# A change to a kernel

A Trainium2 kernel in raw Bass. Each change is traced through the code before it is run; then its result is given, and at the end why.

## The inputs

From the reference program:

~~~python
kernel_name = 'mk_decoder_postln_d1_seqx_r4_ec7d72'
~~~

The reference program's inputs, by name, type and shape:

~~~text
x: float32 [16, 256, 512]
ctx_2048: float32 [16, 256, 512]
L0_attn_Wq: float32 [512, 512]
L0_attn_bq: float32 [512]
L0_attn_Bq: float32 [16, 512]
L0_attn_Aq: float32 [512, 16]
L0_attn_Wk: float32 [512, 512]
L0_attn_bk: float32 [512]
L0_attn_Bk: float32 [16, 512]
L0_attn_Ak: float32 [512, 16]
L0_attn_Wv: float32 [512, 512]
L0_attn_bv: float32 [512]
L0_attn_Bv: float32 [16, 512]
L0_attn_Av: float32 [512, 16]
L0_attn_Wo: float32 [512, 512]
L0_attn_bo: float32 [512]
L0_attn_Bo: float32 [16, 512]
L0_attn_Ao: float32 [512, 16]
L0_xattn_Wq: float32 [256, 256]
L0_xattn_bq: float32 [256]
L0_xattn_Wk: float32 [256, 256]
L0_xattn_bk: float32 [256]
L0_xattn_Wv: float32 [256, 256]
L0_xattn_bv: float32 [256]
L0_xattn_Wo: float32 [256, 256]
L0_xattn_bo: float32 [256]
L0_ffn_w_gating: float32 [2, 512, 2048]
L0_ffn_w_linear: float32 [2048, 512]
~~~

## The kernel

This version passes the check below. Parts that the changes do not touch are left out, as marked.

~~~python
from contextlib import ExitStack
import concourse.bass as bass
from concourse import mybir
F32 = mybir.dt.float32
F32R = mybir.dt.float32r
BF16 = mybir.dt.bfloat16
FP8 = mybir.dt.float8e4
U16 = mybir.dt.uint16
U32 = mybir.dt.uint32
ALU = mybir.AluOpType
ACT = mybir.ActivationFunctionType
AX = mybir.AxisListType
P = 128
NB, L, D = 16, 256, 512
PAIRS = NB // 2
COLS = 2 * L
# ... lines 17 to 20 left out
DC = D // P
SG = P // SDH
PROBS = 5
XH, XK = 16, 16
X_SCALE = XK ** -0.5
CC = L // P
XG = P // XK
TT = D // P
# ... lines 29 to 35 left out
class Waits:
    def __init__(self, engine):
        self.engine, self.seen = engine, {}
    def wait_ge(self, sem, n):
        if n > self.seen.get(id(sem), 0):
            self.engine.wait_ge(sem, n)
            self.seen[id(sem)] = n
class Region:
    def __init__(self, nc, offset, size):
        self.nc, self.at, self.end = nc, offset, offset + size
    def sb(self, name, shape, dt):
        size = {F32: 4, F32R: 4, BF16: 2, FP8: 1}[dt]
        for n in shape[1:]:
            size *= n
        t = self.nc.alloc_sbuf_tensor_at(name, shape, dt, offset=self.at)
        self.at += -(-size // 32) * 32
        assert self.at <= self.end, (name, self.at, self.end)
        return t
class Sems:
    def __init__(self, nc, ctx, tag):
        self.nc, self.ctx, self.tag = nc, ctx, tag
    def sem(self, name):
        return self.ctx.enter_context(self.nc.semaphore(f"{self.tag}_{name}"))
# ... lines 59 to 62 left out
def self_attention_phase(nc, ctx, mem, banks, shared, a, x1_dram, f, wg_dram, wo_dram, sums_dram,
# ... lines 64 to 81 left out
    prob = r.sb("sa_prob", [P, PROBS, 2, L], F32)
# ... lines 83 to 86 left out
    ol = r.sb("sa_ol", [P, COLS], F32R)
# ... lines 88 to 105 left out
    sums = r.sb("sa_sums", [P, 16], F32)
# ... lines 107 to 110 left out
    pj, mb, eb, od = banks[0:3], banks[3:5], banks[5:7], banks[7]
    U = PAIRS * SG
    S = 2 * SG
    STACK_AT = {"q": S, "k": S + 1}
    MAX_AT = 2 * S
    TURN_AT, EXP_AT = MAX_AT + SG, MAX_AT + S
    VALUES_AT = EXP_AT + SG + 1
# ... lines 118 to 122 left out
    at = {job: n for n, job in enumerate(order)}
    last_qkv = at["k", U - 1, 0]
    bank_of = [n % 3 if n <= last_qkv else n % 2 for n in range(len(order))]
    before = [max((m for m in range(n) if bank_of[m] == bank_of[n]), default=None)
# ... lines 127 to 142 left out
    s_e, s_exp, s_av, s_od = s.sem("e"), s.sem("exp"), s.sem("av"), s.sem("od")
    s_sums, s_inv, s_back, s_den = s.sem("sums"), s.sem("inv"), s.sem("back"), s.sem("den")
    s_norm, s_oh, s_ol = s.sem("norm"), s.sem("oh"), s.sem("ol")
# ... lines 146 to 156 left out
        i, left = divmod(slot - after - S - 4, 5)
        return i if left == 0 and 0 <= i < len(f_tiles) else None
    def unit(slot, at_slot, steps=S):
        u, n = divmod(slot - at_slot, S)
        return (u, n) if 0 <= u < U and n < steps else None
    def rows_half(slot, at_slot):
        n, left = divmod(slot - at_slot, S * SG)
        return n if left == 0 and 0 <= n < PAIRS else None
    def split_chunks(slot, at_slots):
        p, left = divmod(slot + S, S * SG)
# ... lines 167 to 180 left out
    def two(n):
# ... lines 182 to 186 left out
    def high_x(act, wait, p, c):
# ... lines 188 to 190 left out
        elif p:
            wait.wait_ge(s_pj, at["k", SG * p - 1, 0] + 1)
# ... lines 193 to 207 left out
    def sync(sp):
        wait = Waits(sp)
# ... lines 210 to 213 left out
        def stack(name, u):
# ... lines 215 to 217 left out
            dst, parts = (qst, "hlh") if name == "q" else (kst, "hhl")
# ... lines 219 to 222 left out
        for half in range(2):
            sp.dma_start(sums_dram[half], inv[1:9, :]).then_inc(s_zero, 16)
        sp.dma_start(ones_dram, kst[1][96:97].bitcast(F32)).then_inc(s_zero, 16)
        for slot in SLOTS:
# ... lines 227 to 254 left out
    def gpsimd(pool):
        wait = Waits(pool)
# ... lines 257 to 267 left out
        for slot in SLOTS:
# ... lines 269 to 294 left out
            for half in range(2):
                p = rows_half(slot, S * (SG - 1 + LATE) + 8 + half)
                if p is not None:
# ... lines 298 to 311 left out
                if p is not None:
# ... lines 313 to 317 left out
    def scalar(act):
        wait = Waits(act)
        wait.wait_ge(s_bias, 64)
        for c in range(DC):
            last = act.activation(raw[:, c * P:(c + 1) * P], bv[:, c:c + 1].broadcast_to([P, P]), ACT.Copy)
        last.then_inc(s_bvx, 1)
        wait.wait_ge(s_bo, 1)
        for slot in SLOTS:
            yield
            if (un := unit(slot, EXP_AT)):
# ... lines 328 to 330 left out
                wait.wait_ge(s_av, (e - PROBS) // 4 + 1)
                act.activation(prob[:, e % PROBS, :, :], eb[e % 2][:, :], ACT.Exp, scale=S_SCALE)\
                   .then_inc(s_exp, 1)
            if (un := unit(slot, TURN_AT + 1, 1)):
# ... lines 335 to 338 left out
            if (un := unit(slot, SUMS_AT, 1)):
# ... lines 340 to 342 left out
                act.dma_start(sums[:, :], sm[0::SDH, :, :].rearrange("j b (s n) -> j (b s) n", n=16))\
                   .then_inc(s_sums, 16)
            if (un := unit(slot, SUMS_AT + 3, 1)):
# ... lines 346 to 348 left out
                act.dma_start(inv[0::SDH, :].rearrange("j (s n) -> j s n", n=16), sums[:, :])\
                   .then_inc(s_back, 16)
            if (un := unit(slot, 2, 1)):
                u = un[0]
                wait.wait_ge(s_av, 2 * SG * (u // SG - 1))
                wait.wait_ge(s_pj, at["v", u, 0] + 1)
                act.activation(v[u // SG % 2][:, u % SG, :], pj[bank_of[at["v", u, 0]]][:, :], ACT.Copy)\
                   .then_inc(s_copied, 1)
            for m, name in enumerate("qk"):
                if (un := unit(slot, 4 + 2 * m, 1)):
                    u = un[0]
                    n = at[name, u, 0]
# ... lines 361 to 364 left out
            for b in range(2):
                if (un := unit(slot, VALUES_AT + SG * b + 1, 1)):
                    u = un[0]
                    wait.wait_ge(s_av, 2 * u + b + 1)
# ... lines 369 to 372 left out
            if (un := unit(slot, SUMS_AT + 7, 1)):
                u = un[0]
                wait.wait_ge(s_norm, u + 1)
                if u:
                    wait.wait_ge(s_pj, at["o", u - 1, 3] + 1)
                act.activation(oh[:, :], oc[:, u % 2].rearrange("p b n -> p (b n)"), ACT.Copy)\
                   .then_inc(s_oh, 1)
            for half in range(2):
                p = rows_half(slot, S * (SG - 1 + LATE) + 9 + half)
                if p is not None:
                    n = 2 * p + half
                    wait.wait_ge(s_nm, n + 1)
                    for t in (0, 1):
                        x, one = xnat[:, 2 * (n % 4) + t, :], slice(2 * half + t, 2 * half + t + 1)
                        act.activation(x, x, ACT.Identity, bias=rstd[:, 2, one], scale=rstd[:, 1, one])\
# ... lines 388 to 390 left out
    def tensor(pe):
        wait = Waits(pe)
        def bank_free(n):
            if before[n] is not None:
                left(wait, before[n])
        def project_chunk(name, u, c):
            n, p = at[name, u, 0], u // SG
# ... lines 398 to 407 left out
            last = split3(pe, pj[bank_of[n]][:, :], lhs, rhs, c == 0, c == DC - 1)
            if c == DC - 1:
                last.then_inc(s_pj, 1)
            elif name == "k" and u % SG == SG - 1:
                last.then_inc(s_xfree, 1)
        def project_out(u, t):
            n, cols = at["o", u, t], slice(t * P, (t + 1) * P)
# ... lines 415 to 417 left out
            split3(pe, pj[bank_of[n]][:, :], [o[:, cols] for o in (oh, ol)],
                   [w["o"][:, u % SG, :] for w in (wh, wl)], True, True).then_inc(s_pj, 1)
        def values(u, b):
            wait.wait_ge(s_exp, S * u + SG * (b + 1))
            wait.wait_ge(s_od, 2 * u + b)
            wait.wait_ge(s_copied, 3 * (u // SG * SG + 2 * b + 1) + 1)
            for of_ones in (False, True):
                for t in range(2):
                    for j in range(SG):
                        h = (u % SG) * SG + j
                        lhs = ones[:, :] if of_ones else \
                            v[(u // SG) % 2][:, 2 * b + t, h * SDH:(h + 1) * SDH]
                        last = pe.matmul(od[32 * j:32 * j + 32, of_ones * L:(of_ones + 1) * L], lhs,
                                         prob[:, (S * u + SG * b + j) % PROBS, t, :],
                                         start=(t == 0), stop=(t == 1))
            last.then_inc(s_av, 1)
        wait.wait_ge(s_bvx, 1)
        for c in range(DC):
            last = pe.matmul(pj[0][:, :], raw[:, c * P:(c + 1) * P], prob_2k[:, c, :],
                             start=(c == 0), stop=(c == DC - 1))
        last.then_inc(s_bo, 1)
        wait.wait_ge(s_bob, 1)
        for slot in SLOTS:
            yield
            for b in range(2):
                if (un := unit(slot, VALUES_AT + SG * b, 1)):
                    values(un[0], b)
            if (un := unit(slot, EXP_AT)):
# ... lines 446 to 449 left out
                wait.wait_ge(s_exp, e - 1)
                for t in range(2):
                    last = pe.matmul(eb[e % 2][:, t * L:(t + 1) * L],
                                     k[0:97, j, b * L + t * P:b * L + (t + 1) * P],
                                     q[0:97, j, b * L:(b + 1) * L], start=True, stop=True)
                last.then_inc(s_e, 1)
            if (un := unit(slot, MAX_AT, SG)):
                u, step = un
                for n in (2 * step, 2 * step + 1):
# ... lines 459 to 462 left out
                    for t in range(2):
                        last = pe.matmul(mb[m % 2][:, t * L:(t + 1) * L],
                                         q[0:96, j, b * L + t * P:b * L + (t + 1) * P],
                                         k[0:96, j, b * L:(b + 1) * L], start=True, stop=True)
                    last.then_inc(s_mb, 1)
            if (un := unit(slot, TURN_AT, 1)):
# ... lines 469 to 474 left out
            if step < 6 and u < U:
# ... lines 476 to 479 left out
    def vector(dve):
        wait = Waits(dve)
# ... lines 482 to 485 left out
        for slot in SLOTS:
            yield
            if (un := unit(slot, MAX_AT, SG)):
# ... lines 489 to 495 left out
            if (un := unit(slot, TURN_AT, 1)):
# ... lines 497 to 501 left out
            for w, t in out_tiles(slot, 1):
                m, n = 2 * (w // SG) + t // 2, at["o", w, t]
# ... lines 504 to 515 left out
            if (un := unit(slot, SUMS_AT + 2, 1)):
                u = un[0]
                wait.wait_ge(s_sums, 16 * (u + 1))
                dve.reciprocal(sums[:, :], sums[:, :]).then_inc(s_inv, 1)
            if (un := unit(slot, SUMS_AT + 5, 1)):
# ... lines 521 to 526 left out
            if i is not None:
# ... lines 528 to 534 left out
            if i is not None:
# ... lines 536 to 538 left out
    class Left:
        def projections(wait):
            wait.wait_ge(s_pj, last_qkv + 1)
        def parts(wait):
            wait.wait_ge(s_st[(U - 1) % 3], 96 * ((U - 1) // 3 + 1))
            wait.wait_ge(s_pl, 2 * U)
        def stacks(wait, n):
            wait.wait_ge(s_e, S * (max(range(n, U, 3)) + 1))
        def values(wait):
            wait.wait_ge(s_av, 2 * U)
        def output(wait):
            wait.wait_ge(s_pj, len(order))
# ... lines 551 to 555 left out
        def bank(wait, n):
            if n < 3:
                left(wait, last_of_bank[n])
            elif n == 7:
                wait.wait_ge(s_od, 2 * U)
            elif n < 5:
                wait.wait_ge(s_mfree, len(m_order))
            elif n < 7:
                wait.wait_ge(s_exp, S * U)
# ... lines 565 to 570 left out
def merge_lora(nc, s, a, names, wh, wl, raw, lora_raw, lora, banks, load_xraw, high_x, low_x):
# ... lines 572 to 588 left out
    with nc.Block() as block:
        @block.sync
        def _(sp):
# ... lines 592 to 596 left out
            for n, name in enumerate(names):
# ... lines 598 to 604 left out
        def _(pe):
            for n in range(4):
                pe.wait_ge(s_rest["b"], n + 1)
                pe.wait_ge(s_rest["a"], n + 1)
                for c in range(DC):
                    if n:
                        pe.wait_ge(s_sum, DC * (n - 1) + c + 1)
                    pe.matmul(banks[c][:, :], lora["b"][0:3 * BLOCK, n, c * P:(c + 1) * P],
                              lora["a"][0:3 * BLOCK, n, :], start=True, stop=True).then_inc(s_pr, 1)
        @block.vector
        def _(dve):
# ... lines 616 to 618 left out
            for n, name in enumerate(names):
                dve.wait_ge(s_w[n], 16)
                for c in range(DC):
                    dve.wait_ge(s_pr, DC * n + c + 1)
                    w = raw[n][:, c, :]
                    dve.scalar_tensor_tensor(w, banks[c][:, :], LORA_SCALE, w, ALU.mult, ALU.add)\
# ... lines 625 to 641 left out
        def _(act):
# ... lines 643 to 647 left out
            for n, name in enumerate(names):
# ... lines 649 to 651 left out
                if n == 0:
                    for c in range(DC):
# ... lines 654 to 660 stand in the diff
    s = Sems(nc, ctx, "xa")
    names = ["q", "k", "v", "o"]
    groups = XH // XG
    ident, mhalf = shared["ident"], shared["mhalf"]
    r = mem("projections")
    wh = {n: r.sb(f"xa_w{n}h", [P, CC, L], F32R) for n in "qkv"}
    wl = {n: r.sb(f"xa_w{n}l", [P, CC, L], F32R) for n in "qkv"}
    xh, xl, ch, cl = (r.sb("xa_" + n, [P, CC, D], F32R) for n in ["xh", "xl", "ch", "cl"])
    craw = r.sb("xa_craw", [P, CC, D], F32)
# ... lines 670 to 672 left out
    wh["o"], wl["o"] = r.sb("xa_woh", [P, CC, L], F32R), r.sb("xa_wol", [P, CC, L], F32R)
    x1 = [r.sb(f"xa_x1_{n}", [P, CC, D], F32) for n in range(4)]
    wraw = mem("weights")
    wraw = {n: wraw.sb(f"xa_wraw_{n}", [P, CC, L], F32) for n in names}
    qst = [mem("weights").sb("xa_qst0", [P, XG // 2, D], F32R)]
    r = mem("stacks")
    for n in (1, 2):
        kst.append(r.sb(f"xa_kst{n}", [P, XG // 2, D], F32R))
        qst.append(r.sb(f"xa_qst{n}", [P, XG // 2, D], F32R))
# ... lines 682 to 692 stand in the diff
    bv = r.sb("xa_bv", [P, CC], F32)
    mneg = r.sb("xa_mneg", [P, 2, 32], F32)
    mrow = r.sb("xa_mrow", [32, 2, P], F32R)
    sums = r.sb("xa_sums", [P, SPREAD], F32)
    stats = r.sb("xa_stats", [P, CC, 6], F32)
    mv = r.sb("xa_mv", [P, CC, 2], F32)
    rstd = r.sb("xa_rstd", [P, 3, CC], F32)
    pj, ob = banks[2], banks[7]
# ... lines 701 to 739 stand in the diff
    s_ones, s_krow = [s.sem("ones0"), s.sem("ones1")], [s.sem(f"krow{n}") for n in range(3)]
    s_bo, s_boe = s.sem("bo"), s.sem("boe")
# ... lines 742 to 749 left out
    s_e, s_exp, s_av = s.sem("e"), s.sem("exp"), s.sem("av")
    s_oc = [s.sem("oc0"), s.sem("oc1")]
    s_sums, s_inv, s_back = s.sem("sums"), s.sem("inv"), s.sem("back")
    s_den = [s.sem("den0"), s.sem("den1")]
    s_o, s_of, s_oh, s_ol = s.sem("o"), s.sem("of"), s.sem("oh"), s.sem("ol")
# ... lines 755 to 758 left out
    def unit(slot, at_slot, steps=S):
        u, n = divmod(slot - at_slot, S)
        return (u, n) if 0 <= u < U and n < steps else None
    def output_half(slot, after):
        halves, left = divmod(slot - OUT_AT - after, S // 2)
        return divmod(halves, 2) if left == 0 and 0 <= halves < 2 * U else None
    def batch(slot, at_slot):
        b, left = divmod(slot - at_slot, BATCH)
        return b if left == 0 and 0 <= b < NB else None
# ... lines 768 to 772 left out
        for half in range(2):
# ... lines 774 to 782 left out
    def high_x(act, wait, b):
        wait.wait_ge(s_x1[b % 4], 16 * (b // 4 + 1))
        if b:
            wait.wait_ge(s_pj, at["q", 2 * b - 1] + 1)
        act.activation(xh[:, :, :], x1[b % 4][:, :, :], ACT.Copy).then_inc(s_hi, 1)
    def high_c(act, wait, b):
        wait.wait_ge(s_c, 16 * (b + 1))
        if b:
            wait.wait_ge(s_pj, at["v", b - 1, 1] + 1)
# ... lines 792 to 800 left out
    def sync(sp):
        wait = Waits(sp)
# ... lines 803 to 805 left out
        def stack(name, u):
# ... lines 807 to 811 left out
            elif u < 3:
                left.stacks(wait, (2, 0)[u - 1])
            dst, order = (qst, (0, 1, 0)) if name == "q" else (kst, (0, 0, 1))
            for r, m in enumerate(order):
# ... lines 816 to 836 left out
        for slot in SLOTS:
# ... lines 838 to 842 left out
            if (un := unit(slot, TURN_AT + 1, 1)):
# ... lines 844 to 850 left out
            if (un := output_half(slot, 1)):
                u, half = un
                wait.wait_ge(s_oc[half], u + 1)
# ... lines 854 to 866 stand in the diff
                (left.rounding, left.values)[half](wait)
                spread = inv_dram[half].rearrange("j (o n) -> j o n", o=1).broadcast_to([8, XK, D])
                sp.dma_start(den[half][:, :], spread).then_inc(s_den[half], 16)
            if (un := unit(slot, STACK_AT, 1)):
                stack("q", un[0])
            if (un := unit(slot, STACK_AT + 5, 1)):
                stack("k", un[0])
            if (b := batch(slot, -40)):
# ... lines 875 to 881 stand in the diff
                    sp.dma_start(rows(x2_dram, b)[:, t, :], x1[b % 4][:, t, :]).then_inc(s_out[b % 4], 16)
            for q in range(2):
                if slot == BATCH * (4 + q):
# ... lines 885 to 887 left out
            if slot == BATCH * 6:
                wait.wait_ge(s_out[0], 32)
                wait.wait_ge(s_out[1], 32)
                left.output(wait)
# ... lines 892 to 894 left out
    def gpsimd(pool):
        wait = Waits(pool)
# ... lines 897 to 901 left out
        yield
        low_c(pool, wait, 0)
# ... lines 904 to 910 stand in the diff
                    wait.wait_ge(s_pjfree, at[job] + 1)
                    if u:
                        wait.wait_ge(s_st[(u - 1) % 3], 192 * ((u - 1) // 3 + 1))
                    pool.tensor_copy(part[name][:, 0, :], raw[name][:, :]).then_inc(s_ph, 1)
# ... lines 915 to 921 stand in the diff
                    wait.wait_ge(s_ol, u)
# ... lines 923 to 933 stand in the diff
                pool.tensor_tensor(ol[:, u // 2 % 2, u % 2], of[:, :],
                                   oh[:, u // 2 % 2, u % 2].bitcast(F32), ALU.subtract)\
                    .then_inc(s_ol, 1)
            if (b := batch(slot, -17)):
# ... lines 938 to 944 stand in the diff
                    wait.wait_ge(s_mv, n + 1)
                    pool.tensor_scalar(rstd[:, 0, one], mv[:, one, 1], EPS, None, ALU.add)\
# ... lines 947 to 956 left out
    def scalar(act):
        wait = Waits(act)
# ... lines 959 to 975 left out
        for t in range(CC):
# ... lines 977 to 980 left out
        for slot in SLOTS:
            yield
            if (un := unit(slot, EXP_AT)):
# ... lines 984 to 1003 stand in the diff
                    m, g = "qk".index(name), u % 2
                    wait.wait_ge(s_pj, n + 1)
                    wait.wait_ge(s_pl, 2 * u + m - 1)
                    act.activation(raw[name][:, :], pj[:, :], ACT.Identity, bias=bqk[:, m, g:g + 1])\
# ... lines 1008 to 1014 stand in the diff
                        left.parts(wait)
                    wait.wait_ge(s_pj, n + 1)
                    for half in range(2):
                        last = act.activation(
# ... lines 1019 to 1032 stand in the diff
                    wait.wait_ge(s_nm, CC * b + t + 1)
                    act.activation(x, x, ACT.Identity, bias=rstd[:, 2, one], scale=rstd[:, 1, one])\
                       .then_inc(s_y, 1)
            if (b := batch(slot, -18)):
                high_x(act, wait, b)
            if (b := batch(slot, -9)):
                high_c(act, wait, b)
    def tensor(pe):
        wait = Waits(pe)
        def project_part(job, i):
            name, n = job[0], at[job]
            if name in "qk":
                b, g = divmod(job[1], 2)
                terms = [(slice(0, D), i, [w[name][:, i, g * P:(g + 1) * P] for w in (wh, wl)],
                          [x[:, i, :] for x in ((xh, xl) if name == "q" else (ch, cl))])]
            elif name == "v":
                b, c0 = job[1], (2 * job[2] + i) * P
                terms = [(slice(i * L, (i + 1) * L), c, [x[:, c, c0:c0 + P] for x in (ch, cl)],
                          [w[name][:, c, :] for w in (wh, wl)]) for c in range(CC)]
            else:
                b, t = job[1], job[2]
                terms = [(slice(0, D), i, [w[name][:, i, t * P:(t + 1) * P] for w in (wh, wl)],
                          [o[:, b % 2, i, :] for o in (oh, ol)])]
            if name == "o":
                wait.wait_ge(s_oh, groups * b + i + 1)
                wait.wait_ge(s_ol, groups * b + i + 1)
            else:
                wait.wait_ge(s_hi, 2 * b + (1 if name == "q" else 2))
                wait.wait_ge(s_low, 2 * b + (1 if name == "q" else 2))
            if i == 0:
                wait.wait_ge(s_boe, CC)
                wait.wait_ge(s_wl, names.index(name) + 1)
                wait.wait_ge(s_pjfree, n)
            for cols, c, lhs, rhs in terms:
                last = split3(pe, pj[:, cols], lhs, rhs, c == 0, c == CC - 1)
            if i == 1:
                last.then_inc(s_pj, 1)
        def mb_free(m):
            if mb_before[m] is None:
# ... lines 1072 to 1090 stand in the diff
        yield
        yield
        yield
# ... lines 1094 to 1096 left out
        for t in range(CC):
            for c in range(CC):
                last = pe.matmul(pj[:, t:t + 1], wraw["o"][:, c, t * P:(t + 1) * P], bv[:, c:c + 1],
                                 start=(c == 0), stop=(c == CC - 1))
        last.then_inc(s_bo, 1)
        for slot in SLOTS:
            yield
            if (un := unit(slot, EXP_AT)):
# ... lines 1105 to 1111 left out
                if eb_before[e] is None:
                    left.bank(wait, eb[e])
                else:
                    wait.wait_ge(s_exp, eb_before[e] + 1)
                pe.matmul(banks[eb[e]][:, :], kst[u % 3][rows_of, head // 2, t * P:(t + 1) * P],
                          qst[u % 3][rows_of, head // 2, :], start=True, stop=True).then_inc(s_e, 1)
            if (un := unit(slot, MAX_AT)):
                u, n = un
                m, t = m_at[un], n // 2 % TT
                rows_of = slice((n + 1) % 2 * 64, (n + 1) % 2 * 64 + XROWS)
                wait.wait_ge(s_st[u % 3], 192 * (u // 3 + 1))
# ... lines 1123 to 1140 stand in the diff
            wait.wait_ge(s_wh, names.index(n) + 1)
            dve.tensor_tensor(wl[n][:, :, :], wraw[n][:, :, :], wh[n][:, :, :].bitcast(F32),
                              ALU.subtract).then_inc(s_wl, 1)
# ... lines 1144 to 1148 left out
        for slot in SLOTS:
            yield
            if (un := unit(slot, MAX_AT)):
# ... lines 1152 to 1154 left out
                column = (n + 1) % 2 * 16 + n // 8 * 4 + n // 2 % TT
                dve.tensor_reduce(mneg[:, u % 2, column:column + 1], banks[mb[m]][:, :], AX.X, ALU.max,
                                  negate=True).then_inc(s_mfree, 1)
            if slot == 20:
                left.parts(wait)
# ... lines 1160 to 1163 left out
            if (un := unit(slot, TURN_AT, 1)):
                u = un[0]
                m = m_at[u, "turn"]
# ... lines 1167 to 1173 stand in the diff
                    x = x1[b % 4]
                    wait.wait_ge(s_boe, CC)
# ... lines 1176 to 1178 left out
                    wait.wait_ge(s_pjfree, n + 1)
                    dve.bn_stats(stats[:, t, :], x[:, t, :]).then_inc(s_bn, 1)
# ... lines 1181 to 1187 stand in the diff
    class Left:
        def projections(wait):
            wait.wait_ge(s_pj, max(at["q", U - 1], at["k", U - 1], at["v", NB - 1, 1]) + 1)
        def parts(wait):
            wait.wait_ge(s_st[(U - 1) % 3], 192 * ((U - 1) // 3 + 1))
            wait.wait_ge(s_pl, 2 * U)
# ... lines 1194 to 1202 stand in the diff
            elif n in mb:
                wait.wait_ge(s_mfree, len(m_order))
            elif n == 7:
                wait.wait_ge(s_oc[0], U)
                wait.wait_ge(s_oc[1], U)
            else:
                wait.wait_ge(s_exp, S * U)
# ... lines 1210 to 1213 left out
def ffn_phase(nc, ctx, mem, banks, shared, left, wg_dram, wo_dram, x2_dram, wg, s_wg, x2_first, s_first, out):
    s = Sems(nc, ctx, "ff")
    ident, mhalf = shared["ident"], shared["mhalf"]
    r = mem("projections")
    wg = wg + [r.sb(f"ff_wg{q}", [P, 2, DC, D], BF16) for q in range(len(wg), QUARTERS)]
    wo = r.sb("ff_wo", [P, HT, D], BF16)
    hq = [r.sb("ff_hq0", [P, HT, COLS], BF16)]
    gelu = r.sb("ff_gelu", [P, 4, COLS], BF16)
# ... lines 1222 to 1232 stand in the diff
    stats = r.sb("ff_stats", [P, 4, 6], F32)
    mv = r.sb("ff_mv", [P, 4, 2], F32)
    rstd = r.sb("ff_rstd", [P, 2, 4], F32)
    tb, gb, ub, lb = ([banks[n] for n in pair] for pair in [(3, 4), (1, 5), (6, 0), (7, 2)])
# ... lines 1237 to 1239 left out
    s_tb, s_x8, s_xq = s.sem("tb"), s.sem("x8"), s.sem("xq")
# ... lines 1241 to 1249 left out
        wait = Waits(sp)
# ... lines 1251 to 1280 left out
    def gpsimd(pool):
        wait = Waits(pool)
# ... lines 1283 to 1285 left out
        for p in range(PAIRS + 1):
            for h in range(HT):
                yield
                n = HT * p + h
                if p < PAIRS:
                    wait.wait_ge(s_hm, n + 1)
                    wait.wait_ge(s_hq, n - 3)
                    pool.tensor_tensor(total[:, n % 4, :], prod[:, n % 4, :], mag[:, n % 4, :],
# ... lines 1294 to 1303 left out
    def scalar(act):
        wait = Waits(act)
        def round_x(p, c):
# ... lines 1307 to 1309 left out
            act.activation(x8[:, c % 2, :], tb[c % 2][:, :], ACT.Copy, saturate=False)\
# ... lines 1311 to 1316 left out
            act.activation(xq[p % 2][:, c, :], x8[:, c % 2, :], ACT.Copy).then_inc(s_xq, 1)
        yield
        yield
        for c in range(DC):
            yield
            if c == 0:
                left.values(wait, 0)
# ... lines 1324 to 1337 left out
    def tensor(pe):
        wait = Waits(pe)
        def turn_x(p, c):
            wait.wait_ge(s_x2[p % 3], 16 * (p // 3 + 1))
            wait.wait_ge(s_x8, DC * p + c - 1)
            for t in range(4):
                last = pe.transpose(tb[c % 2][:, t * P:(t + 1) * P],
                                    x2[p % 3][:, t, c * P:(c + 1) * P], ident[:, :])
            last.then_inc(s_tb, 1)
        def down(p, t):
# ... lines 1348 to 1353 left out
            for h in range(HT):
                last = pe.matmul(lb[n % 2][:, :], hq[p % 2][:, h, t * P:(t + 1) * P],
                                 wo[:, h, :], start=(h == 0), stop=(h == HT - 1))
            last.then_inc(s_lb, 1)
# ... lines 1358 to 1364 left out
        for p in range(PAIRS + 1):
            for h in range(HT):
                yield
                n = HT * p + h
                if p < PAIRS:
# ... lines 1370 to 1372 left out
                    for k, banks, done, free in [(0, gb, s_gb, s_gelu), (1, ub, s_ub, s_prod)]:
# ... lines 1374 to 1376 left out
                        for c in range(DC):
                            last = pe.matmul(banks[n % 2][:, :],
                                             wg[q][:, k, c, h % 4 * P:(h % 4 + 1) * P],
                                             xq[p % 2][:, c, :],
                                             start=(c == 0), stop=(c == DC - 1))
                        last.then_inc(done, 1)
# ... lines 1383 to 1386 left out
    def vector(dve):
        wait = Waits(dve)
        def product(n):
# ... lines 1390 to 1396 left out
            dve.tensor_scalar(mag[:, n % 4, :].bitcast(U16), prod[:, n % 4, :].bitcast(U16),
                              EXPONENT_BF16, None, ALU.bitwise_and).then_inc(s_he, 1)
            wait.wait_ge(s_he, n + 1)
            dve.tensor_scalar(mag[:, n % 4, :], mag[:, n % 4, :], F8_SMALLEST, F8_ROUND,
                              ALU.max, ALU.mult).then_inc(s_hm, 1)
        def round_product(n):
# ... lines 1403 to 1405 left out
            dve.tensor_tensor(hq[n // HT % 2][:, n % HT, :], total[:, n % 4, :], mag[:, n % 4, :],
# ... lines 1407 to 1416 left out
        left.values(wait, 0)
        left.parts(wait)
        LAG = 2
        for p in range(PAIRS + 1):
            for h in range(HT):
# ... lines 1422 to 1439 left out
                elif p and p < PAIRS and h % 4 == 1 and h > 4:
# ... lines 1441 to 1448 left out
def kernel(**inputs):
# ... lines 1450 to 1467 left out
    a = {"x": give("x", x_in.reshape(-1, D)),
         "xT": give("xT", x_in.reshape(PAIRS, COLS, D).transpose(0, 2, 1))}
    lora_a = []
    for n in "qkvo":
# ... lines 1472 to 1478 left out
        lora_a.append(low)
# ... lines 1480 to 1493 left out
    out = nc.dram_tensor("out", (NB * L, D), F32, kind="ExternalOutput").ap()
    f = {"wg": give("wg", inputs["L0_ffn_w_gating"]), "wo": give("wo", inputs["L0_ffn_w_linear"])}
    build(nc, a, x, f, out)
# ... lines 1497 to 1503 stand in the diff
        turns.append(0)
        if CROSS_AT <= slot < CROSS_AT + CROSS_PRELUDE:
            turns.append(1)
        elif slot >= CROSS_SLOTS_AT:
            turns += [1] * (4 if slot < TAIL_AT else 3)
    for slot in range(turns.count(1) - CROSS_PRELUDE, steps[1] - CROSS_PRELUDE):
        beside = slot in FFN_AT or (slot > FFN_AT[-1] and (slot - FFN_AT[-1]) % 2 == 0)
        turns += [1] + [2] * beside
    return turns + [2] * (steps[2] - turns.count(2))
def build(nc, a, x, f, out):
    def scratch(name, shape, dt):
        return nc.dram_tensor(name, shape, dt, kind="Internal").ap()
    x1 = scratch("x1", (NB * L, D), F32)
    x2 = scratch("x2", (NB * L, D), F32)
    inv = scratch("inv", (2, 8, D), F32)
    one_row = scratch("one_row", (1, 4, COLS), F32)
    wg_rounded = scratch("wg_rounded", (QUARTERS, P, 2, DC, D), BF16)
    wo_rounded = scratch("wo_rounded", (P, HT, D), BF16)
    stretches, start = {}, 1152
    for name, size in [("projections", 73728), ("parts", 10240), ("stacks", 49152), ("values", 26624),
                       ("output", 20480), ("rows", 16384), ("rounding", 6144), ("sums", 12288),
                       ("weights", 8192), ("shared", 544), ("self_small", 1664), ("cross_small", 1664),
# ... lines 1526 to 1532 stand in the diff
        ctx.enter_context(nc.sbuf_tensor("arena", [P, (start - 1152) // 4], F32))
        banks = [ctx.enter_context(nc.psum_tensor(f"bank{n}", [P, 512], F32)) for n in range(8)]
        r = mem("shared")
        shared = {"ident": r.sb("ident", [P, P], F32), "mhalf": r.sb("mhalf", [P, 4], F32)}
        r = mem("rows")
        wg = [r.sb(f"wg{q}", [P, 2, DC, D], BF16) for q in range(2)]
        x2_first = mem("sums").sb("x2_first", [P, 4, D], F32)
        s = Sems(nc, ctx, "next")
        s_wg, s_first = [s.sem(f"wg{q}") for q in range(QUARTERS)], s.sem("x2_first")
        prelude, first, left, slots = self_attention_phase(
            nc, ctx, mem, banks, shared, a, x1, f, wg_rounded, wo_rounded, inv, one_row)
        then, left, more = cross_attention_phase(
            nc, ctx, mem, banks, shared, left, x, x1, x2, inv, one_row, wg_rounded, wg, s_wg, x2_first, s_first)
        last, rest = ffn_phase(
            nc, ctx, mem, banks, shared, left, wg_rounded, wo_rounded, x2, wg, s_wg, x2_first, s_first, out)
        turns = turns_of_phases([slots, more, rest])
        def program(name, engine):
            phases = [p[name](engine) for p in (first, then, last)]
# ... lines 1551 to 1571 left out
~~~

## The check

Each version is built for the chip and then run in the instruction-level simulator with its race detector on. The run must end, and the outputs must be finite and agree with the reference within bounds. A version can fail by a data race, a semaphore race, a deadlock, NaN or inf, wrong values, a read of memory that it has not written, or a refusal by the build. The simulator fills memory that was never written with NaN and refuses most reads of bytes that still belong to an earlier tile.

## Change 1, to the kernel above

~~~diff
--- before.py
+++ after.py
@@ -654,7 +654,7 @@
                         high_x(act, Waits(act), 0, c)
 XROWS = 3 * XK
 XTILES = XG * TT
-XPROBS = 12
+XPROBS = 12, 16
 SPREAD = D * 4 // P
 def cross_attention_phase(nc, ctx, mem, banks, shared, left, a, x1_dram, x2_dram, inv_dram, ones_dram, wg_dram,
                           wg, s_wg, x2_first, s_first):
@@ -682,11 +682,13 @@
     parts, values, rounding = mem("parts"), mem("values"), mem("rounding")
     v = [m.sb(f"xa_v{n}", [P, TT, 2, XH // 2, 2 * XK], F32) for n, m in enumerate([parts, r])]
     oh = r.sb("xa_oh", [P, 2, groups, D], F32R)
-    prob = values.sb("xa_prob", [P, XPROBS, D], F32)
+    prob = [values.sb(f"xa_prob{n}", [P, D], F32) for n in range(XPROBS[0])]
     oc = [rounding.sb(f"xa_oc{n}", [P, D], F32) for n in range(2)]
     den = [m.sb(f"xa_den{n}", [P, D], F32) for n, m in enumerate([rounding, values])]
     of = parts.sb("xa_of", [P, D], F32)
-    ol = mem("output").sb("xa_ol", [P, 2, groups, D], F32R)
+    output = mem("output")
+    ol = output.sb("xa_ol", [P, 2, groups, D], F32R)
+    prob += [output.sb(f"xa_prob{n}", [P, D], F32) for n in range(*XPROBS)]
     r = mem("cross_small")
     bqk = r.sb("xa_bqk", [P, 2, 2], F32)
     bo = r.sb("xa_bo", [P, CC], F32)
@@ -701,39 +703,38 @@
     U = NB * 2
     S = XTILES
     STACK_AT = 20
-    MAX_AT, TURN_AT, EXP_AT = S + 8, 2 * S + 10, 2 * S + 18
+    MAX_AT, TURN_AT, EXP_AT = S + 8, 2 * S + 10, 2 * S + 20
     BATCH = 2 * S
+    GROUP = 8
+    VALUES_AT = EXP_AT + GROUP + 2
     OUT_AT = EXP_AT + 19
     ONES_AT = 82
     PRELUDE = 5
-    part_slots = {}
+    slot_of = {}
     for u in range(U):
-        part_slots["q", u] = [S * u + 2, S * u + 6]
-        part_slots["k", u] = [S * u + 10, S * u + 14]
+        slot_of["q", u] = S * u + 2
+        slot_of["k", u] = S * u + 10
     for b in range(NB):
-        part_slots["v", b, 0] = [BATCH * b + 26, BATCH * b + 30]
-        part_slots["v", b, 1] = [BATCH * b + 50, BATCH * b + 54]
-        part_slots["o", b, 0] = [BATCH * (b + 2) + 58, BATCH * (b + 2) + 62]
-        part_slots["o", b, 1] = [BATCH * (b + 3) + 18, BATCH * (b + 3) + 22]
+        for t in range(CC):
+            slot_of["v", b, t] = BATCH * b + S * t + 26
+            slot_of["o", b, t] = BATCH * (b + 2) + S * t + 50
     for t in range(CC):
-        part_slots["o", NB - 1, t] = [BATCH * (NB + 1) + n for n in ((26, 58), (60, 62))[t]]
-    slot_of = {j: slots[-1] for j, slots in part_slots.items()}
+        slot_of["o", NB - 1, t] = BATCH * (NB + 1) + (58, 60)[t]
     at = {j: n for n, j in enumerate(sorted(slot_of, key=lambda j: slot_of[j]))}
-    parts_in, ends_in = {}, {}
-    for job in part_slots:
-        ends_in.setdefault(slot_of[job], []).append(job)
-        for i, slot in enumerate(part_slots[job]):
-            parts_in.setdefault(slot, []).append((job, i))
+    jobs_in = {}
+    for job in at:
+        jobs_in.setdefault(slot_of[job], []).append(job)
     m_order = [(S * u + MAX_AT + n, 0, (u, n)) for u in range(U) for n in range(S)]
     m_order += [(S * u + TURN_AT, 1, (u, "turn")) for u in range(U)]
     m_at = {job: n for n, (_, _, job) in enumerate(sorted(m_order, key=lambda m: m[:2]))}
-    def in_turn(count, two, three, begin):
-        at_bank = [two[n % 2] if n < begin else three[n % 3] for n in range(count)]
-        before = [max((m for m in range(max(0, n - 4), n) if at_bank[m] == at_bank[n]), default=None)
+    def in_turn(count, few, more, begin):
+        places = [few[n % len(few)] if n < begin else more[n % len(more)] for n in range(count)]
+        before = [max((m for m in range(max(0, n - 2 * len(more)), n) if places[m] == places[n]), default=None)
                   for n in range(count)]
-        return at_bank, before
+        return places, before
     mb, mb_before = in_turn(len(m_order), (3, 4), (3, 4, 1), (S + 1) * 4)
     eb, eb_before = in_turn(S * U, (5, 6), (5, 6, 0), S * 2)
+    place, prob_before = in_turn(S * U, *(range(n) for n in XPROBS), S * 2)
     SLOTS = range(max(slot_of.values()) + 12)
     s_w = {n: s.sem("w" + n) for n in names}
     s_bias, s_wh, s_wl = s.sem("bias"), s.sem("wh"), s.sem("wl")
@@ -854,13 +855,13 @@
                 wait.wait_ge(s_back, 16 * (2 * u + half))
                 sum_rows = oc[half][(1 - half) * XK::2 * XK, :].rearrange("j (s n) -> j s n", n=SPREAD)
                 sp.dma_start(sums[:, :], sum_rows).then_inc(s_sums, 16)
-            if (un := output_half(slot, 9)):
+            if (un := output_half(slot, 7)):
                 u, half = un
                 wait.wait_ge(s_inv, 2 * u + half + 1)
                 wait.wait_ge(s_den[half], 16 * u)
                 sp.dma_start(inv_dram[half][half::2, :].rearrange("j (s n) -> j s n", n=SPREAD),
                              sums[:, :]).then_inc(s_back, 16)
-            if (un := output_half(slot, 14)):
+            if (un := output_half(slot, 11)):
                 u, half = un
                 wait.wait_ge(s_back, 16 * (2 * u + half + 1))
                 wait.wait_ge(s_o, 2 * u + half - 1)
@@ -875,7 +876,7 @@
                 load_c(sp, wait, b)
             if (b := batch(slot, -27)):
                 load_x(sp, wait, b)
-            for job in ends_in.get(slot - 9, []):
+            for job in jobs_in.get(slot - 9, []):
                 if job[0] == "o":
                     _, b, t = job
                     wait.wait_ge(s_y, CC * b + t + 1)
@@ -904,7 +905,7 @@
         yield
         for slot in SLOTS:
             yield
-            for job in ends_in.get(slot - 2, []):
+            for job in jobs_in.get(slot - 2, []):
                 if job[0] in "qk":
                     name, u = job
                     n = 2 * u + "qk".index(name)
@@ -915,7 +916,7 @@
                     wait.wait_ge(s_ph, n + 1)
                     pool.tensor_tensor(part[name][:, 1, :], raw[name][:, :],
                                        part[name][:, 0, :].bitcast(F32), ALU.subtract).then_inc(s_pl, 1)
-            if (un := output_half(slot, 21)):
+            if (un := output_half(slot, 17)):
                 u, half = un
                 wait.wait_ge(s_den[half], 16 * (u + 1))
                 if half == 0:
@@ -923,11 +924,11 @@
                 left.parts(wait)
                 pool.tensor_tensor((of, oc[1])[half][:, :], oc[half][:, :], den[half][:, :], ALU.mult)\
                     .then_inc(s_o, 1)
-            if (un := unit(slot, OUT_AT + 39, 1)):
+            if (un := unit(slot, OUT_AT + 35, 1)):
                 u = un[0]
                 wait.wait_ge(s_o, 2 * u + 2)
                 pool.tensor_tensor(of[:, :], of[:, :], oc[1][:, :], ALU.add).then_inc(s_of, 1)
-            if (un := unit(slot, OUT_AT + 43, 1)):
+            if (un := unit(slot, OUT_AT + 39, 1)):
                 u = un[0]
                 wait.wait_ge(s_oh, u + 1)
                 left.output(wait)
@@ -938,7 +939,7 @@
                 low_x(pool, wait, b)
             if (b := batch(slot, -8)):
                 low_c(pool, wait, b)
-            for job in ends_in.get(slot - 3, []):
+            for job in jobs_in.get(slot - 3, []):
                 if job[0] == "o":
                     _, b, t = job
                     n, one = CC * b + t, slice(t, t + 1)
@@ -984,20 +985,24 @@
                 u, n = un
                 e = S * u + n
                 wait.wait_ge(s_e, e + 1)
-                wait.wait_ge(s_av, (e - XPROBS) // 4 + 1)
-                left.values(wait)
-                act.activation(prob[:, e % XPROBS, :], banks[eb[e]][:, :], ACT.Exp, scale=X_SCALE)\
+                if prob_before[e] is not None:
+                    wait.wait_ge(s_av, prob_before[e] // GROUP + 1)
+                elif place[e] < XPROBS[0]:
+                    left.values(wait)
+                else:
+                    left.output(wait)
+                act.activation(prob[place[e]][:, :], banks[eb[e]][:, :], ACT.Exp, scale=X_SCALE)\
                    .then_inc(s_exp, 1)
             if (un := output_half(slot, 0)):
                 u, half = un
-                wait.wait_ge(s_av, S // 4 * u + 4 * half + 4)
+                wait.wait_ge(s_av, S // GROUP * u + 2 * half + 2)
                 if half == 0:
                     wait.wait_ge(s_o, 2 * u - 1)
                 else:
                     wait.wait_ge(s_of, u)
                 left.rounding(wait)
                 act.activation(oc[half][:, :], ob[:, :], ACT.Copy).then_inc(s_oc[half], 1)
-            for job in ends_in.get(slot - 1, []):
+            for job in jobs_in.get(slot - 1, []):
                 n = at[job]
                 if job[0] in "qk":
                     name, u = job
@@ -1008,7 +1013,7 @@
                        .then_inc(s_pjfree, 1)
                 elif job[0] == "v":
                     _, b, t = job
-                    wait.wait_ge(s_av, S // 4 * 2 * (b - 1))
+                    wait.wait_ge(s_av, S // GROUP * 2 * (b - 1))
                     if b % 2:
                         left.stacks(wait, 1)
                     else:
@@ -1019,14 +1024,14 @@
                             v[b % 2][:, 2 * t:2 * t + 2, half, :, half * XK:(half + 1) * XK],
                             columns(pj[:, :])[:, :, half], ACT.Copy)
                     last.then_inc(s_pjfree, 1)
-            if (un := unit(slot, OUT_AT + 41, 1)):
+            if (un := unit(slot, OUT_AT + 37, 1)):
                 u = un[0]
                 wait.wait_ge(s_of, u + 1)
                 left.stacks(wait, 1)
                 if u >= 4:
                     wait.wait_ge(s_pj, at["o", u // 2 - 2, CC - 1] + 1)
                 act.activation(oh[:, u // 2 % 2, u % 2], of[:, :], ACT.Copy).then_inc(s_oh, 1)
-            for job in ends_in.get(slot - 6, []):
+            for job in jobs_in.get(slot - 6, []):
                 if job[0] == "o":
                     _, b, t = job
                     one, x = slice(t, t + 1), x1[b % 4][:, t, :]
@@ -1072,19 +1077,20 @@
                 left.bank(wait, mb[m])
             else:
                 wait.wait_ge(s_mfree, mb_before[m] + 1)
-        def values(u, quad):
-            half, t = quad // 4, quad % 4
-            wait.wait_ge(s_exp, S * u + 4 * quad + 4)
+        def values(u, group):
+            half, t0 = group // 2, group % 2 * 2
+            wait.wait_ge(s_exp, S * u + GROUP * (group + 1))
             wait.wait_ge(s_pjfree, at["v", u // 2, 1] + 1)
             wait.wait_ge(s_ones[u // 2 % 2], 2)
-            if t == 0:
+            if t0 == 0:
                 wait.wait_ge(s_oc[1 - half], u + half)
                 left.bank(wait, 7)
-            for j in range(4):
-                last = pe.matmul(ob[32 * j:32 * j + 32, :],
-                                 v[(u // 2) % 2][:, t, half, 4 * (u % 2) + j, :],
-                                 prob[:, (S * u + 4 * quad + j) % XPROBS, :],
-                                 start=(t == 0), stop=(t == TT - 1))
+            for t in (t0, t0 + 1):
+                for j in range(4):
+                    last = pe.matmul(ob[32 * j:32 * j + 32, :],
+                                     v[(u // 2) % 2][:, t, half, 4 * (u % 2) + j, :],
+                                     prob[place[S * u + 16 * half + 4 * t + j]][:, :],
+                                     start=(t == 0), stop=(t == TT - 1))
             last.then_inc(s_av, 1)
         yield
         yield
@@ -1123,18 +1129,17 @@
                 mb_free(m)
                 pe.matmul(banks[mb[m]][:, :], qst[u % 3][rows_of, n // 8, t * P:(t + 1) * P],
                           kst[u % 3][rows_of, n // 8, :], start=True, stop=True).then_inc(s_mb, 1)
-            if (un := unit(slot, EXP_AT + 34, 1)):
-                values(un[0], 7)
-            if (un := unit(slot, EXP_AT + 6, S - 7)) and un[1] % 4 == 0:
-                values(un[0], un[1] // 4)
+            if (un := unit(slot, VALUES_AT)) and un[1] % GROUP == 0:
+                values(un[0], un[1] // GROUP)
             if (un := unit(slot, TURN_AT, 1)):
                 u = un[0]
                 m = m_at[u, "turn"]
                 mb_free(m)
                 wait.wait_ge(s_mfree, m_at[u, S - 1] + 1)
                 pe.transpose(banks[mb[m]][0:32, 0:P], mneg[:, u % 2, :], ident[:, :]).then_inc(s_mb, 1)
-            for job, i in parts_in.get(slot, []):
-                project_part(job, i)
+            for job in jobs_in.get(slot, []):
+                for i in range(2):
+                    project_part(job, i)
     def vector(dve):
         wait = Waits(dve)
         def low_w(n):
@@ -1167,7 +1172,7 @@
                 wait.wait_ge(s_mb, m + 1)
                 wait.wait_ge(s_row[u % 2], 32 * (u // 2))
                 dve.tensor_copy(mrow[:, u % 2, :], banks[mb[m]][0:32, 0:P]).then_inc(s_mfree, 1)
-            for job in ends_in.get(slot - 1, []):
+            for job in jobs_in.get(slot - 1, []):
                 if job[0] == "o":
                     n = at[job]
                     _, b, t = job
@@ -1181,7 +1186,7 @@
                     wait.wait_ge(s_bn, CC * b + t + 1)
                     wait.wait_ge(s_nm, CC * b + t - 1)
                     dve.bn_aggr(mv[:, t, :], stats[:, t, :]).then_inc(s_mv, 1)
-            if (un := output_half(slot, 8)):
+            if (un := output_half(slot, 6)):
                 k = 2 * un[0] + un[1]
                 wait.wait_ge(s_sums, 16 * (k + 1))
                 dve.reciprocal(sums[:, :], sums[:, :]).then_inc(s_inv, 1)
@@ -1194,9 +1199,9 @@
         def stacks(wait, n):
             wait.wait_ge(s_e, S * (max(range(n, U, 3)) + 1))
         def values(wait, n):
-            wait.wait_ge(s_av, S // 4 * 2 * (max(range(n, NB, 2)) + 1))
+            wait.wait_ge(s_av, S // GROUP * 2 * (max(range(n, NB, 2)) + 1))
         def probabilities(wait):
-            wait.wait_ge(s_av, S // 4 * U)
+            wait.wait_ge(s_av, S // GROUP * U)
         def bank(wait, n):
             if n == 2:
                 wait.wait_ge(s_pjfree, len(at))
@@ -1222,11 +1227,11 @@
     r = mem("stacks")
     hq += [r.sb("ff_hq1", [P, HT, COLS], BF16)]
     x2 = [x2_first] + [r.sb(f"ff_x2_{n}", [P, 4, D], F32) for n in range(1, 3)]
-    x8 = mem("parts").sb("ff_x8", [P, 2, COLS], FP8)
-    r = mem("output_rest")
+    r = mem("parts")
+    x8 = r.sb("ff_x8", [P, 2, COLS], FP8)
     prod = r.sb("ff_prod", [P, 4, COLS], BF16)
-    mag = r.sb("ff_mag", [P, 4, COLS], BF16)
-    xq = [m.sb(f"ff_xq{n}", [P, DC, COLS], BF16) for n, m in enumerate([r, mem("values")])]
+    mag = mem("output_rest").sb("ff_mag", [P, 4, COLS], BF16)
+    xq = [mem(where).sb(f"ff_xq{n}", [P, DC, COLS], BF16) for n, where in enumerate(["sums_rest", "values"])]
     total = mem("weights").sb("ff_total", [P, 4, COLS], F32)
     r = mem("ffn_small")
     warm = r.sb("ff_warm", [P, 4], F32)
@@ -1497,7 +1502,7 @@
     r = run_bass_kernel_spmd(nc, [arrays], core_ids=[0])
     return r.results[0]["out"].reshape(NB, L, D)
 CROSS_AT, CROSS_PRELUDE, CROSS_SLOTS_AT, TAIL_AT = 253, 5, 260, 281
-FFN_AT = [1022, 1046, 1070, 1078, 1086, 1094, 1106]
+FFN_AT = [1022, 1046, 1070, 1078, 1086, 1094, 1108]
 def turns_of_phases(steps):
     turns = []
     for slot in range(steps[0]):
@@ -1526,7 +1531,8 @@
                        ("ffn_small", 256)]:
         stretches[name] = start, size
         start += size
-    stretches["output_rest"] = stretches["output"][0] + 8192, 12288
+    stretches["output_rest"] = stretches["output"][0] + 16384, 4096
+    stretches["sums_rest"] = stretches["sums"][0] + 8192, 4096
     def mem(name):
         return Region(nc, *stretches[name])
     with ExitStack() as ctx:
~~~

### Trace

1. Hunks in order.
   - XPROBS becomes the pair 12, 16.
   - `prob` becomes a list: 12 tiles in "values", 4 in "output" after `ol`.
   - EXP_AT moves from 2S+18 to 2S+20. GROUP=8 and VALUES_AT are new.
   - The split jobs (`part_slots`) become one slot each (`slot_of`, `jobs_in`), and v and o move.
   - `in_turn` is generalised and also yields `place` and `prob_before`.
   - SP, Pool and DVE output offsets shrink (9→7, 14→11, 21→17, 39→35, 43→39, 41→37, 8→6).
   - ACT's exp waits use `prob_before`. The s_av counts are rescaled from 4 to 8 tiles.
   - PE `values` handles two t per call, and jobs run both parts in one slot.
   - In the FFN, `prod` goes to "parts", `mag` to output+16384 and xq0 to sums+8192. FFN_AT's last entry goes 1106→1108.

2. Constants. XG = 128/16 = 8 and TT = 4, so S = 32 and BATCH = 64. MAX_AT = 40, TURN_AT = 74, EXP_AT = 84, VALUES_AT = 94, OUT_AT = 103. TURN_AT is 2*32+10 = 74.

3. Space.
   - "values": 12*2048 + 2048 (den1) = 26624, exactly its size.
   - "output": ol 2*2*512*4 = 8192, plus 4*2048 gives 16384 of 20480. `mag` takes 4096 at 16384 and ends at 20480.
   - "parts" in the FFN: x8 1024 + prod 4096 = 5120 of 10240.
   - "sums": x2_first 8192 + xq0 4096 = 12288.

   All fit.

4. Is `prod` over `v[0]` ordered? v0 takes parts 0..8191 and prod takes 1024..5119. The vector program has `left.values(wait, 0)` before its loop, now s_av >= 4*2*15 = 120, which is the last group of batch 14. That closes the overlap.

5. Prob slots. For e < 64 the place is e%12. e=12 has before 0, group 0, which PE issues at slot 94, while the exp is at slot 96. e=20 has before 8, group 1 at slot 102, exp at 104.
   Across the switch, e=64 takes place 0, whose last user is 60 in group 7. PE issues that group at 94+56 = 150, but ACT's exp is at slot 148. Can PE reach 150 while ACT waits? Exps 0..63 are done. e=65 uses bank 0 with no predecessor, and e=66 uses bank 5 with before 62. No projection job falls in 148..150. Nothing printed there needs exp 64, so it drains. e=76 is the first in place 12 and takes `left.output(wait)`, so the new tiles are guarded.

6. `values`. Group g of u reads e = 32u+8g..+7 and waits `s_exp >= S*u + GROUP*(group+1)`. Index 16*half+4*t+j covers the same eight. t=0 starts in each 32-row quadrant and t=1..3 add, so accumulation is unchanged. ACT copies half 0 at 103+32u after group 1 at 102+32u (s_av 4u+2), and half 1 at 119+32u after group 3 at 118+32u. Group 2 at 110+32u waits s_oc[0] >= u+1, raised at slot 103+32u. Counts agree.

7. Job slots modulo 32: q 2, k 10, o 18, v 26, with the last o at 1146 and 1148. They are distinct, and PE's order equals `at`. Which waits depend on a job ending early? v(b,1) now runs at 64b+58. Before, its parts ran at 64b+50 and 64b+54.

8. Who waits for v(b-1,1)? `high_c` on ACT, called by `batch(slot, -9)` at slot 64b-9, waits `s_pj, at["v", b - 1, 1] + 1`. That job is now at slot 64(b-1)+58 = 64b-6, three slots later. Previously it ended at 64b-10, one slot before. So ACT stops at 64b-9 until PE gets through 64b-6. Does PE need ACT on the way?

9. b=1: high_c at slot 55, v(0,1) at 58. Exps start at slot 84, so PE's jobs need no exp. The preceding k job's evacuation is at slot 43. It passes.

10. b=2: high_c(2) at slot 119, v(1,1) at 64+32+26 = 122. On ACT, slot 119 first issues exp e=35, then the oc copy (needs group 3 from PE slot 118, available), then high_c(2), which blocks. s_exp can reach only 36.
    On PE the `EXP_AT` branch comes first in each slot and the `jobs_in` loop comes last. eb uses two banks for e < 64, so eb_before[e] = e-2:
    - slot 120: e=36, before 34, needs s_exp >= 35. It passes.
    - slot 121: e=37, before 35, needs 36. It passes.
    - slot 122: e=38, before 36, bank 5, `wait.wait_ge(s_exp, eb_before[e] + 1)` needs 37.

    Exp 36 is in ACT's slot 120, behind high_c(2). The v(1,1) job, whose second part increments s_pj, is behind e=38's wait in PE's slot 122.

11. Can anything open this ring? The window of `in_turn` for n=38 is 32..37; the same-bank members are 32, 34 and 36, maximum 36, so the wait is real. s_pj rises only once per job on PE, in order, and at["v",1,1]+1 counts that very job. s_exp rises only on ACT's exps. `Waits` drops a wait only if an equal or larger value was already seen, and neither was. The Trainium skill's page on the big picture says each engine has its own instruction stream and synchronises only through semaphores. The PSUM page calls ScalarE's queue strict FIFO, so ACT does not run exp 36 ahead. On TensorE, by that page, only LDWEIGHTS is pulled ahead while matmuls stay in order. How phases interleave does not matter, because both orders lie within the cross phase on one engine each.

12. b>=3: high_c at 64b-9, e0 = 64b-93 >= 99, three banks. PE at 64b-6 issues e0+3, needing exp e0, which ACT issued in its own slot before high_c. That would pass, so the ring exists only in the two-bank stretch.

13. Remaining places. `v` on ACT at 64b+27 waits s_av 8(b-1), whose last group is at 64b+22. Pool's chain at 120, 136, 138, 142 (u=0) comes before its next `of` write at 152. FFN: the last exp is at slot 1107 and the seventh FFN turn at 1108. The guards for xq0 in "sums" stand in left-out lines and are not judged.

14. Weighing. The ring at cross slots 119 to 122 is certain on every schedule: ACT waits for v(1,1), PE waits for exp 36, and each sits behind the other's wait. It would be met early, before any output is complete. No race was found ahead of it. The forecast is a deadlock.

Verdict before the run: it deadlocks (chance of passing: 3 in 100).

### Result

The version deadlocked.

~~~text
DeadlockException: Deadlock detected!
simulate(): machine quiescent with 61 timeline(s) still parked — deadlock:
  core 0 I-1040: parked on SemWait { wait: SyncWait { sync_type: semaphore, id: 198, ant_name: Some("xa_inv"), wait_mode: sem_ge_imm, wait_value: Some(2), wait_reg: None }, receive_overhead_ns: 0 }
  core 0 I-14146: parked on SemWait { wait: SyncWait { sync_type: semaphore, id: 193, ant_name: Some("xa_exp"), wait_mode: sem_ge_imm, wait_value: Some(37), wait_reg: None }, receive_overhead_ns: 29 }
~~~

## Trying a fix

Step 10 found it: `xa_exp` at 37 is PE's wait for e=38, behind which v(1,1) sits, while `high_c(2)` holds exp 36. `xa_inv` at 2 stalls downstream. `high_c` must follow v(b-1,1); moving v earlier would crowd the self phase. `low_c` follows `high_c`.

~~~diff
--- before.py
+++ after.py
@@ -938,5 +938,5 @@
             if (b := batch(slot, -17)):
                 low_x(pool, wait, b)
-            if (b := batch(slot, -8)):
+            if (b := batch(slot, -4)):
                 low_c(pool, wait, b)
             for job in jobs_in.get(slot - 3, []):
@@ -1041,5 +1041,5 @@
             if (b := batch(slot, -18)):
                 high_x(act, wait, b)
-            if (b := batch(slot, -9)):
+            if (b := batch(slot, -5)):
                 high_c(act, wait, b)
     def tensor(pe):
~~~

For b=2, `high_c` now stands at slot 123, after exps 36 to 39, so PE passes e=38 and issues v(1,1) at slot 122. `low_c` follows at 124, and the k job needing both stands at 138. No count or space changes. The remaining risk is a later fault that the ring hid: the FFN's `xq0` in `sums_rest`, whose guards are left out, or the phase interleaving around slot 1108. A pass is likely. Chance of passing: 77 in 100.

The patched version passed the check.

The run confirms the moves together: the ring is gone (not run on a chip). Neither hunk was tested alone. `high_c` and `low_c` lose four slots of lead before the k job at 64b+10. "`high_c` must follow v(b-1,1)" is too strong for slots: at 120, exp 36 already precedes it. That an earlier v "would crowd the self phase" rests on left-out lines and was not tested.

## Why change 1 failed

A wait that stands in an earlier slot than its producer is safe only if the producer's queue can get there without anything that the waiter's engine issues later. Before the change the last part of v(1,1) ran at 64+54 = 118, one slot ahead of `high_c(2)`, and that protected the wait.

The rule comes from the code's queue order and semaphore counts. The Trainium skill's PSUM page adds that ScalarE is strict FIFO and matmuls keep order, so a chip would hang too (not run).

The trace in hindsight. The forecast was right, and by the real cause; steps 8 and 10 decided it. On recounting, one slip is in step 1: it lists 41→37 among the SP, Pool and DVE offsets, but that line is ScalarE's `oh` copy. Nothing in the forecast rests on it. The failing run settles step 11's question whether anything opens the ring. Step 5's claim that the switch at e=64 drains is supported by the patched version, which keeps those lines. Step 12's claim that batches from 3 on would pass with three banks follows from the code but was not tested: the failing run stopped earlier, and the patched version moves `high_c` for each later batch too. Step 13 rightly left the xq0 guards in "sums" unjudged because they are left out; the patched version passed with that placement. The trace did not derive the `xa_inv` waiter, which is likely a consequence and not a separate fault.

To carry over. When a job moves to a later slot, find every wait for its completion on other engines. If the waiter now stands in an earlier slot than the job, check whether the job's queue needs anything that the waiter's engine issues afterwards, especially where only two buffers alternate.
